# A change to a kernel

A Trainium2 kernel in raw Bass. Each change is traced through the code before it is run; then its result is given, and at the end why.

## The inputs

From the reference program:

~~~python
kernel_name = 'mk_gnn_ffn_d1_gnn_r16_0338d9'
~~~

The reference program's inputs, by name, type and shape:

~~~text
x: float32 [625, 768]
src: int32 [20000]
dst: int32 [20000]
L0_gnn_W1: float32 [768, 1024]
L0_gnn_a_src1: float32 [4, 256]
L0_gnn_a_dst1: float32 [4, 256]
L0_gnn_b1: float32 [1024]
L0_gnn_g1: float32 [1024]
L0_gnn_be1: float32 [1024]
L0_gnn_Wr1: float32 [768, 1024]
L0_gnn_br1: float32 [1024]
L0_gnn_W2: float32 [1024, 768]
L0_gnn_a_src2: float32 [1, 768]
L0_gnn_a_dst2: float32 [1, 768]
L0_gnn_b2: float32 [768]
L0_gnn_g2: float32 [768]
L0_gnn_be2: float32 [768]
L0_gnn_Wr2: float32 [1024, 768]
L0_gnn_br2: float32 [768]
L0_ffn_ln1_g: float32 [768]
L0_ffn_ln1_b: float32 [768]
L0_ffn_ln2_g: float32 [768]
L0_ffn_ln2_b: float32 [768]
L0_ffn_Wq: float32 [12, 768, 64]
L0_ffn_Wk: float32 [12, 768, 64]
L0_ffn_Wv: float32 [12, 768, 64]
L0_ffn_Wp: float32 [768, 768]
L0_ffn_bp: float32 [768]
L0_ffn_Wg: float32 [768, 8]
L0_ffn_W1: float32 [8, 768, 3072]
L0_ffn_b1: float32 [8, 3072]
L0_ffn_W2: float32 [8, 3072, 768]
L0_ffn_b2: float32 [8, 768]
~~~

## The kernel

This version passes the check below. Parts that the changes do not touch are left out, as marked.

~~~python
from contextlib import ExitStack
import concourse.bass as bass
from concourse import mybir
F32, F16, I32, U32 = mybir.dt.float32, mybir.dt.float16, mybir.dt.int32, mybir.dt.uint32
ACT = mybir.ActivationFunctionType
ALU = mybir.AluOpType
AX_X = mybir.AxisListType.X
BIG = 1e30
BANK = 512
SLOT = 2 * BANK
SLOTS = 4
NORM_ORDER = (("res2", 0), ("res2", 1), ("hT", 0), ("res2", 2), ("V", 0), ("hT", 1), ("res2", 3), ("hT", 2),
              ("res2", 4), ("V", 1), ("hT", 3), ("V", 2), ("hT", 4), ("V", 3), ("V", 4))
def item_plan(T, HEADS, FH, FC):
    plan = [(("edges",), "D"), (("bounds",), "D")]
    plan += [(("x0T", t), "AD"[t % 2]) for t in range(T)]
    for t in range(T):
        plan += [(("xl1", t), "A"), (("count", t), "D")]
    for layer, heads in ((1, HEADS), (2, 1)):
        if layer == 2:
            for t in range(T + 1):
                if t < T:
# ... lines 23 to 49 left out
        if t < T:
            plan.append((("proj", t), "D"))
        if 2 <= t < T + 2:
            plan.append((("h2T", t - 2), "A"))
        if t >= 3:
            plan.append((("gate", t - 3), "A"))
    plan += [(("rank",), "D"), (("ids",), "D")]
    return plan
def gnn_moe_kernel(nc, x, src, dst, g_W1, g_as1, g_ad1, g_b1, g_g1, g_be1, g_Wr1, g_br1, g_W2, g_as2, g_ad2,
                   g_b2, g_g2, g_be2, g_Wr2, g_br2, ln1_g, ln1_b, ln2_g, ln2_b, Wq, Wk, Wv, Wp, bp, Wg,
                   W1, b1, W2, b2, out):
    N, D = x.shape
    NE = src.shape[0]
    P = 125
    T = N // P
    HEADS, HID = g_as1.shape
    HC = HEADS * HID
    FH, _, HS = Wq.shape
    E, _, DF = W1.shape
    KD, KH = D // 128, HC // 128
    FC = FH * HS // 128
    G, J = 40, NE // (40 * P)
    assert T * P == N and G * J * P == NE and FC * 128 == FH * HS and HS == 64
    SCALE = float(D) ** -0.5
    EPS = 1e-5
    PP, NP = P + 1, N + 1
    C, CW = 6, DF // 6
    CK = CW // 128
    assert CW == BANK and C % 2 == 0
    BR = 128
    NB = T + E - 1
    assert BR * T >= N
    plan = item_plan(T, HEADS, FH, FC)
# ... lines 83 to 86 left out
    n2_dram = nc.dram_tensor("token_rows", [N, D], F32, kind="Internal").ap()
    total_dram = nc.dram_tensor("total_rows", [N, D], F32, kind="Internal").ap()
    NOWHERE = 2048
    assert N < NOWHERE
    with ExitStack() as ctx:
        def sem(name):
            return ctx.enter_context(nc.semaphore(name))
        SW = 6144
        area = ctx.enter_context(nc.sbuf_tensor("area", [128, 6 * SW], F32))
        TW, XW, CWD = KH * (N + 1), T * D, T * N
        low = ctx.enter_context(nc.sbuf_tensor("low", [128, TW + 2 * XW + CWD], F32))
        psum = ctx.enter_context(nc.psum_tensor("psum", [128, SLOTS * SLOT], F32))
        def A(slot, at, n, parts=128):
            return area[0:parts, slot * SW + at:slot * SW + at + n]
        def v3(ap, a):
            return ap.rearrange("p (a b) -> p a b", a=a)
        T_ = low[:, 0:TW]
        X_ = low[0:P, TW:TW + XW]
        S_ = low[0:P, TW + XW:TW + 2 * XW]
        C_ = low[0:P, TW + 2 * XW:TW + 2 * XW + CWD]
# ... lines 107 to 114 left out
        def parts(slot, n):
            return [A(slot, q * n // 2, n // 2).bitcast(F16) for q in range(2)]
        SCALE_UP = 64.0
# ... lines 118 to 120 left out
        AHEAD_G = 4
# ... lines 122 to 143 left out
        OT = [v3(T_[:, q * KD * (N + 1) // 2:(q + 1) * KD * (N + 1) // 2].bitcast(F16), KD) for q in range(2)]
        hT = [v3(A(4, q * KD * (N + 1) // 2, KD * (N + 1) // 2).bitcast(F16), KD) for q in range(2)]
        assert KD * (N + 1) <= KD * D and T == 5
        QW, KW = T * 64, FC * NP // 2
# ... lines 148 to 150 left out
        QT = [[v3(q_places[2 * h + part].bitcast(F16), T) for part in range(2)] for h in range(FH)]
        KT = [v3(A(3, part * KW, KW).bitcast(F16), FC) for part in range(2)]
        Vt = [v3(A(2, part * T * D // 2, T * D // 2, P).bitcast(F16), T) for part in range(2)]
        O = v3(A(0, 0, T * D, P), T)
# ... lines 155 to 158 left out
        ROWS = 5
# ... lines 160 to 170 left out
        RING = 6
# ... lines 172 to 174 left out
        xt = T_[:, 0:D]
        turned = v3(xt, KD)
        at_t = [D]
        def carve(n):
            at_t[0] += n
            assert at_t[0] <= 4400
            return T_[:, at_t[0] - n:at_t[0]]
        ht = [v3(carve(D // 2).bitcast(F16), KD) for _ in range(2)]
        hid = [carve(CW) for _ in range(2)]
        hidT = [[v3(carve(CW // 2).bitcast(F16), CK) for _ in range(2)] for _ in range(2)]
        UNITS = [(w, c, q) for s in range(1, C + 2) for w, c in ((1, s - 1), (2, s - 2)) if 0 <= c < C
                 for q in range(2)]
        U = len(UNITS)
        unit_of = {key: u for u, key in enumerate(UNITS)}
        assert U % RING == 0
        def unit_parts(u):
            w, c, q = UNITS[u]
            n = (KD if w == 1 else CK) // 2
            return [part[:, q * n:(q + 1) * n, :] for part in (w1_s if w == 1 else w2_s)[c]]
        def raw_view(u):
            return v3(raw[u % RING], (KD if UNITS[u][0] == 1 else CK) // 2)
        smalls = ctx.enter_context(nc.sbuf_tensor("smalls", [128, 528], F32))
        carved = [0]
        def small(parts, *shape, dt=F32):
            n = 1
            for k in shape:
                n *= k
            v = smalls[0:parts, carved[0]:carved[0] + n]
            carved[0] += n
            assert carved[0] <= 528
            if dt is not F32:
                v = v.bitcast(dt)
            return v3(v, shape[0]) if len(shape) == 2 else v
        ident, ones = small(128, 128), small(128, 128)
# ... lines 209 to 214 left out
        cols = small(128, 4, KD)
        wg_s = small(128, KD, E)
        token_id = small(P, T)
# ... lines 218 to 224 left out
        at2 = [5120]
        def scratch(parts, *shape):
            n = shape[0] * (shape[1] if len(shape) == 2 else 1)
            v = A(2, at2[0], n, parts)
            at2[0] += n
            assert at2[0] <= SW
            return v3(v, shape[0]) if len(shape) == 2 else v
        lg, sel, cum = scratch(P, T, E), scratch(P, T, E), scratch(P, T + 1, E)
# ... lines 233 to 236 left out
        before = A(3, 2 * KW + N + D, PP // 2, P).bitcast(F16)[:, 0:P]
        ones16 = scratch(P, PP // 2).bitcast(F16)[:, 0:P]
        sel16 = v3(scratch(P, T * E // 2).bitcast(F16), T)
        reached, here = scratch(P, T, NB + 1), scratch(P, T, NB)
        first_rows, row_in, block_of = scratch(P, NB + 1), scratch(P, T), scratch(P, T)
        iota128 = scratch(P, 64).bitcast(F16)
        here16 = v3(scratch(P, T * NB // 2).bitcast(F16), T)
        ids_f = scratch(128, NB)
        row_hot = v3(A(2, 0, T * 64, P).bitcast(F16), T)
        b2_parts = T_[0:112, 3760:3760 + D // 2].bitcast(F16)
        ids_all = T_[:, 3760 + D // 2:3760 + D // 2 + NB + 3].bitcast(U32)
        ids_now, ids_next = (T_[:, k:k + 1].bitcast(U32) for k in (3760 + D // 2 + NB + 3, 3760 + D // 2 + NB + 4))
        assert KD * (N + 1) <= 3760 and 3760 + D // 2 + NB + 5 <= 4400
        b1_parts = T_[0:112, 4400:4400 + CW // 2].bitcast(F16)
        b1_pick = T_[0:112, 4400 + CW // 2:4400 + CW // 2 + E * C // 2].bitcast(F16)
        x_in = [sem(f"x_in{t}") for t in range(T)]
        edges_in, rows1_in, rows2_in = sem("edges_in"), sem("rows1_in"), sem("rows2_in")
        arows1_in, arows2_in, x2_in, small_in = sem("arows1_in"), sem("arows2_in"), sem("x2_in"), sem("small_in")
        w1g_in, wr1g_in, w2g_in, wr2g_in = sem("w1g_in"), sem("wr1g_in"), sem("w2g_in"), sem("wr2g_in")
        wq_in, wk_in, wv_in, wp_in, late_in = sem("wq_in"), sem("wk_in"), sem("wv_in"), sem("wp_in"), sem("late_in")
        consts = sem("consts")
        made = sem("made")
        act_emptied, dve_emptied = sem("act_emptied"), sem("dve_emptied")
        step = sem("step")
# ... lines 261 to 284 left out
        hthi_ok = sem("hthi_ok")
        turned_ok = sem("turned_ok")
        xt_in, xt_used, xtT, ht_ok = sem("xt_in"), sem("xt_used"), sem("xtT"), sem("ht_ok")
        hid_mm, hid_cp, hid_tr, hid_relu, hid_used = (sem(n) for n in ("hid_mm", "hid_cp", "hid_tr", "hid_relu", "hid_used"))
        hidhi_ok = sem("hidhi_ok")
        y_cp, y_out, rest_in = sem("y_cp"), sem("y_out"), sem("rest_in")
        go = sem("go")
        spots_ok, ids_ok, ids_copied = sem("spots_ok"), sem("ids_ok"), sem("ids_copied")
        sel_ok = sem("sel_ok")
        def place(name, n=SLOT, parts=128):
            s = item[name] % SLOTS
            return psum[0:parts, s * SLOT:s * SLOT + n]
        def free(pe, name):
            if item[name] >= SLOTS:
                who, n = emptied[item[name] - SLOTS]
                pe.wait_ge(act_emptied if who == "A" else dve_emptied, n)
        def done(eng, name):
            eng.wait_ge(made, item[name] + 1)
        def was_emptied(eng, name):
            who, n = emptied[item[name]]
            eng.wait_ge(act_emptied if who == "A" else dve_emptied, n)
        def tview(name, k, n, parts=128):
            return v3(place(name, k * 128, parts), k)[:, :, 0:n]
        def bcast(row, parts):
            return bass.AP(tensor=row.tensor, offset=row.offset, ap=[[0, parts], [1, row.shape[0]]])
        def spread(ap, shape, keep):
            steps = [[0, shape[1]], [0, shape[2]]]
            steps[keep - 1] = [1, shape[keep]]
            return bass.AP(tensor=ap.tensor, offset=ap.offset, ap=[[ap.ap[0][0], shape[0]], *steps])
        PARTS = ((0, 0), (0, 1), (1, 0))
        LATE = 16 * (3 + 2 * C + 2)
        ROWS_OUT = 32 * T
        def wait_split(eng, a, u, back_=0):
            eng.wait_ge(low_ok, a * U + (1 + back_) * U + u + 1)
        def wait_chunk(eng, a, w, c):
            wait_split(eng, a, unit_of[w, c, 1])
        HALVES = (slice(0, 64), slice(64, 128))
        AHEAD, PER_STEP = 3, U // (C + 2)
        assert U % (C + 2) == 0
        def slice_(convert, a, b, k):
            for u in range(k * PER_STEP, (k + 1) * PER_STEP):
                convert(a, b, u)
        EARLY = 2 * PER_STEP
        def expert_blocks(eng, convert, converted, first_tokens, block_steps, block_end):
            blocks = eng.value_load(nblocks[0:1, 0:1], min_val=1, max_val=NB)
            first_tokens(0)
            for u in range(converted, AHEAD * PER_STEP):
                convert(0, 0, u)
            with eng.Fori(0, blocks) as b:
                e = eng.value_load(tab[0:1, 0, bass.ds(b, 1)], min_val=0, max_val=E - 1)
                a = eng.value_load(tab[0:1, 1, bass.ds(b, 1)], min_val=0, max_val=E - 1)
                is_first = eng.value_load(tab[0:1, 2, bass.ds(b, 1)], min_val=0, max_val=1)
                new_next = eng.value_load(tab[0:1, 3, bass.ds(b, 1)], min_val=0, max_val=1)
                SPLIT = C + 2 - AHEAD
                with eng.If(is_first > 0):
                    for s_ in range(SPLIT):
                        block_steps(b, e, s_)
                        slice_(convert, a, b, s_ + AHEAD)
                with eng.Else():
                    for s_ in range(SPLIT):
                        block_steps(b, e, s_)
                with eng.If(new_next > 0):
                    for s_ in range(SPLIT, C + 2):
                        block_steps(b, e, s_)
                        slice_(convert, a + 1, b + 1, s_ - SPLIT)
                with eng.Else():
                    for s_ in range(SPLIT, C + 2):
                        block_steps(b, e, s_)
                block_end(b)
# ... lines 354 to 380 left out
            def load_heads(whole, W, signal):
                for k in range(KD):
                    sp.dma_start(v3(whole, KD)[:, k, :].rearrange("p (h s) -> p h s", h=FH),
                                 W[:, k * 128:(k + 1) * 128, :].rearrange("h p s -> p h s")).then_inc(signal, 16)
# ... lines 385 to 403 left out
            def load_unit(e, u):
                w, c, q = UNITS[u]
                if w == 1:
                    half_chunk = W1[e, q * D // 2:(q + 1) * D // 2, c * CW:(c + 1) * CW]
                else:
                    half_chunk = W2[e, c * CW + q * CW // 2:c * CW + (q + 1) * CW // 2, :]
                sp.dma_start(raw_view(u), half_chunk.rearrange("a (k p) n -> p (a k) n", p=128))\
                    .then_inc(raw_in[u % RING], 16)
# ... lines 412 to 441 left out
        def _(pool):
            n = [0]
            def link(ins):
                n[0] += 1
                ins.then_inc(pstep, 1)
                pool.wait_ge(pstep, n[0])
# ... lines 448 to 463 left out
            def inverse_root(t0, t1):
                norms[0] += 1
                pool.wait_ge(var_ok, norms[0])
                link(pool.tensor_scalar(rstd[:, t0:t1], mv[:, t0:t1, 1], EPS, None, ALU.add))
                pool.tensor_tensor(rstd[:, t0:t1], rstd[:, t0:t1], half[:, t0:t1], ALU.pow).then_inc(rstd_ok, 1)
            for t in range(T):
                inverse_root(t, t + 1)
            def split(loaded, n, whole, high_low):
                pool.wait_ge(loaded, n)
                link(pool.tensor_scalar(whole, whole, SCALE_UP, None, ALU.mult))
                link(pool.tensor_copy(high_low[0], whole))
                pool.tensor_tensor(high_low[1], whole, high_low[0], ALU.subtract).then_inc(weights_split, 1)
# ... lines 476 to 490 left out
            def inverse_root_twice(t):
                norms[0] += 1
                pool.wait_ge(var_ok, norms[0])
                var, once, twice, square = mv[:, t, 1:2], rstd[:, t:t + 1], rstd_twice[:, t:t + 1], scale_square[:, t:t + 1]
                link(pool.tensor_scalar(once, var, EPS, None, ALU.add))
                link(pool.tensor_tensor(once, once, half[:, t:t + 1], ALU.pow))
                link(pool.tensor_tensor(square, once, once, ALU.mult))
                link(pool.tensor_tensor(square, square, var, ALU.mult))
                link(pool.tensor_scalar(square, square, EPS, None, ALU.add))
                link(pool.tensor_tensor(square, square, half[:, t:t + 1], ALU.pow))
                pool.tensor_tensor(twice, once, square, ALU.mult).then_inc(rstd_ok, 1)
# ... lines 502 to 516 left out
            link(pool.memset(zero8, 0.0))
            link(pool.memset(least8, 0.0))
            link(pool.memset(least8[:, 0:1], -1.0))
            link(pool.memset(tab, 0))
            link(pool.iota(token_id, pattern=[[P, T]], base=-NOWHERE, channel_multiplier=1,
                           allow_small_or_imprecise_dtypes=True))
            link(pool.iota(first_rows, pattern=[[BR, NB + 1]], base=0, channel_multiplier=0,
                           allow_small_or_imprecise_dtypes=True))
            link(pool.iota(iota128, pattern=[[1, 128]], base=0, channel_multiplier=0,
                           allow_small_or_imprecise_dtypes=True))
            link(pool.iota(block_no, pattern=[[1, NB]], base=0, channel_multiplier=0, allow_small_or_imprecise_dtypes=True))
            link(pool.iota(iota8, pattern=[[1, E]], base=0, channel_multiplier=0, allow_small_or_imprecise_dtypes=True))
            pool.iota(desc8, pattern=[[-1, E]], base=E, channel_multiplier=0,
# ... lines 530 to 543 left out
            link(pool.memset(y_o, 0.0))
            def fetch_tokens(column, copies):
                pool.tensor_copy(ids_next, column).then_inc(ids_copied, 1)
                pool.wait_ge(ids_copied, copies)
                pool.sem_inc(go, 1)
                pool.indirect_dma_start(xt, None, n2_dram, bass.IndirectOffsetOnAxis(ap=ids_next, axis=0),
                                        bounds_check=N - 1, oob_is_err=False).then_inc(xt_in, 16)
            def fetch_rest(column, copies):
                pool.tensor_copy(ids_now, column).then_inc(ids_copied, 1)
                pool.wait_ge(ids_copied, copies)
                pool.sem_inc(go, 1)
                pool.indirect_dma_start(y_o, None, total_dram, bass.IndirectOffsetOnAxis(ap=ids_now, axis=0),
                                        bounds_check=N - 1, oob_is_err=False).then_inc(rest_in, 16)
            def send_rows():
                pool.indirect_dma_start(out, bass.IndirectOffsetOnAxis(ap=ids_now, axis=0), y_o, None,
                                        bounds_check=N - 1, oob_is_err=False).then_inc(y_out, 16)
            pool.wait_ge(n2_out, ROWS_OUT)
            pool.wait_ge(ids_ok, 1)
            fetch_tokens(ids_all[:, 1:2], 1)
            pool.wait_ge(routed, 1)
            blocks = pool.value_load(nblocks[0:1, 0:1], min_val=1, max_val=NB)
            pool.wait_ge(total_out, ROWS_OUT)
            pool.wait_ge(ht_ok, 1)
            fetch_tokens(ids_all[:, 2:3], 2)
            with pool.Fori(0, blocks) as b:
                pool.wait_ge(y_cp, b + 1)
                pool.sem_inc(go, 1)
                send_rows()
                pool.wait_ge(y_out, b * 16 + 16)
                pool.sem_inc(go, 1)
                fetch_rest(ids_all[:, bass.ds(b + 1, 1)], b * 2 + 3)
                pool.wait_ge(ht_ok, b + 2)
                pool.sem_inc(go, 1)
                fetch_tokens(ids_all[:, bass.ds(b + 3, 1)], b * 2 + 4)
            blocks = pool.value_load(nblocks[0:1, 0:1], min_val=1, max_val=NB)
            pool.wait_ge(y_cp, blocks + 1)
            pool.sem_inc(go, 1)
            send_rows()
            pool.wait_ge(y_out, blocks * 16 + 16)
            pool.sem_inc(go, 1)
            pool.wait_ge(xt_in, blocks * 16 + 32)
            pool.sem_inc(go, 1)
        @block.scalar
        def _(act):
            last = [-1]
            def emptied_by(name, ins):
                assert plan[item[name]][1] == "A" and item[name] > last[0]
                last[0] = item[name]
                ins.then_inc(act_emptied, 1)
            def copy(name, dst, src):
                done(act, name)
                emptied_by(name, act.activation(dst, src, ACT.Copy))
# ... lines 596 to 599 left out
            def no_edge(d):
                act.wait_ge(counted, d + 1)
                act.activation(absent[:, d, :], counts[:, d, :], ACT.Relu, scale=-BIG, bias=big).then_inc(absent_ok, 1)
            for d in range(T):
                lo = act.value_load(ri[0:1, 2 * d + 1:2 * d + 2], min_val=0, max_val=G - 1)
# ... lines 605 to 609 left out
                with act.Fori(0, groups) as i:
                    act.wait_ge(src_act_ready[d], i + 1)
                    act.activation(distance[:, 0:N], iota16[:, 0:N], ACT.Abs, scale=-1.0,
                                   bias=eT[:, 0, J - 1, bass.ds(lo + i, 1)]).then_inc(distance_ok[d], 1)
                    act.wait_ge(distance_ok[d], i + 2)
                    act.sem_inc(act_turn, 1)
                    act.wait_ge(oh_used[d], i + 1)
                    act.activation(oh_src[:, bass.ds(i % AHEAD_G * (J * NP) + (J - 1) * NP, N)], distance[:, 0:N],
                                   ACT.Relu, scale=-1.0, bias=ones[0:P, 0:1]).then_inc(src_act_ready[d], 1)
                copy(("xl1", d), xl1[:, d, :], place(("xl1", d), HC, P))
                if d >= 1:
                    no_edge(d - 1)
            no_edge(T - 1)
            def xl2_copy(t):
                done(act, ("xl2", t))
                emptied_by(("xl2", t), act.activation(xl2[:, t, :], place(("xl2", t), D, P), ACT.Copy, scale=1.0 / SCALE_UP))
            def graph_high(loaded, high_low):
                act.wait_ge(loaded, 16)
                act.activation(high_low[0], staged, ACT.Copy, scale=SCALE_UP).then_inc(g_high, 1)
# ... lines 629 to 643 left out
                    def probT_copy():
                        if i >= 4:
                            done(act, ("agg", layer, i - 4))
                        copy(("probT", layer, i - 2), probT[i % 2], tview(("probT", layer, i - 2), T, P, P))
                    def source_row(h):
                        copy(("src_row", layer, h), src_row[h % 2], place(("src_row", layer, h), N, P))
# ... lines 650 to 667 left out
            def V_high(t):
                done(act, ("V", t))
                act.activation(Vt[0][:, t, :], place(("V", t), D, P), ACT.Copy, scale=1.0 / SCALE_UP).then_inc(part_high, 1)
            def weights_high(loaded, whole, high_low):
                act.wait_ge(loaded, 16 * KD)
                act.activation(high_low[0], whole, ACT.Copy, scale=SCALE_UP).then_inc(w_high, 1)
# ... lines 674 to 676 left out
            def hT_high_part(t):
                done(act, ("hT", t))
                if t >= 2:
                    act.wait_ge(hT_low, t - 1)
                raw_ = v3(hT_raw[t % 2], KD)
                for k in range(KD):
                    ins = act.activation(raw_[:, k, :], tview(("hT", t), KD, P)[:, k, :],
                                         ACT.Identity, scale=cols[:, 0, k:k + 1], bias=cols[:, 1, k:k + 1])
                emptied_by(("hT", t), ins)
                was_emptied(act, ("hT", t))
                act.activation(hT[0][:, :, t * P:(t + 1) * P], raw_, ACT.Copy).then_inc(hT_high, 1)
# ... lines 688 to 704 left out
            for c in range(FC):
                done(act, ("KT", c))
                act.activation(KT[0][:, c, 0:N], place(("KT", c), N), ACT.Copy, scale=1.0 / SCALE_UP).then_inc(part_high, 1)
            n = T * FH
            act.wait_ge(zeroed, 2)
            for i in range(n + 3):
                if 2 <= i < n + 2:
# ... lines 712 to 715 left out
                    act.activation(attT[i % 2][0][:, 0:k, 0:P], tview(("attT", i - 2), k, P, P),
                                   ACT.Copy).then_inc(part_high, 1)
                if i < n:
                    was_emptied(act, ("score", i))
# ... lines 720 to 725 left out
            for t in range(T):
                done(act, ("OT", t))
                act.activation(OT[0][:, :, t * P:(t + 1) * P], tview(("OT", t), KD, P), ACT.Copy).then_inc(OT_high, 1)
            act.wait_ge(late_in, LATE)
            act.activation(b1_parts, b1_rows, ACT.Copy).then_inc(b1_high, 1)
            act.wait_ge(zeroed, 3)
            for p0 in (0, 64):
                ins = act.activation(b2_parts[p0:p0 + E], b2_rows[p0:p0 + E], ACT.Copy)
            ins.then_inc(b2_high, 1)
            def early_high(u):
                act.wait_ge(raw_in[u], 16)
                act.activation(unit_parts(u)[0], raw_view(u), ACT.Copy).then_inc(high_ok, 1)
            for u in (0, 1):
                early_high(u)
# ... lines 740 to 744 left out
                emptied_by(("h2T", t), ins)
                if t >= 1:
                    copy(("gate", t - 1), lg[:, t - 1, :], place(("gate", t - 1), E, P))
            copy(("gate", T - 1), lg[:, T - 1, :], place(("gate", T - 1), E, P))
            for u in range(2, EARLY):
                early_high(u)
            act.wait_ge(routed, 1)
            act.sem_inc(hid_cp, 2)
            def high_part(a, b, u):
                w, c, q = UNITS[u]
                if c == C - 1:
                    act.wait_ge(n2_out, ROWS_OUT)
                if c == 2:
                    was_emptied(act, ("ids",))
                act.wait_ge(raw_in[u % RING], a * (U // RING * 16) + (u // RING + 1) * 16)
                act.wait_ge(hid_mm if w == 1 else hid_used, b * C + (c + 1))
                act.activation(unit_parts(u)[0], raw_view(u), ACT.Copy).then_inc(high_ok, 1)
            def tokens_high(b):
                act.wait_ge(turned_ok, b + 1)
                act.wait_ge(hid_mm, b * C + C)
                act.activation(ht[0], turned, ACT.Copy).then_inc(hthi_ok, 1)
            def block_steps(b, e, s_):
                if s_ < C:
                    act.wait_ge(hid_mm, b * C + (C + s_ + 1))
                    act.wait_ge(hid_tr, b * C + (s_ + 1))
                    act.activation(hid[s_ % 2], psum[:, (s_ % 2) * BANK:(s_ % 2 + 1) * BANK],
                                   ACT.Relu).then_inc(hid_cp, 1)
                if 1 <= s_ <= C:
                    c = s_ - 1
                    act.wait_ge(hid_tr, b * C + (c + 3))
                    act.wait_ge(hid_used, b * C + (C + c - 1))
                    act.activation(hidT[c % 2][0], v3(psum[:, (2 + c % 2) * BANK:(3 + c % 2) * BANK], CK),
                                   ACT.Copy).then_inc(hidhi_ok, 1)
                if s_ == C:
                    tokens_high(b + 1)
            def block_end(b):
                pass
            expert_blocks(act, high_part, EARLY, tokens_high, block_steps, block_end)
        @block.vector
        def _(dve):
            n = [0]
            def link(ins):
                n[0] += 1
                ins.then_inc(step, 1)
                dve.wait_ge(step, n[0])
            last = [-1]
            def emptied_by(name, ins):
                assert plan[item[name]][1] == "D" and item[name] > last[0]
                last[0] = item[name]
                ins.then_inc(dve_emptied, 1)
            norms = [0]
            def moments(view, width, t0=0, t1=T):
                for t in range(t0, t1):
                    for q in range(2):
                        ins = dve.bn_stats(stats[:, t, 6 * q:6 * q + 6], view[:, t, q * width // 2:(q + 1) * width // 2])
                link(ins)
                for t in range(t0, t1):
                    ins = dve.bn_aggr(mv[:, t, :], stats[:, t, :])
                ins.then_inc(var_ok, 1)
                norms[0] += 1
            def variance(view, width, t0=0, t1=T):
                moments(view, width, t0, t1)
                dve.wait_ge(rstd_ok, norms[0])
            def normal(out_, in_, t):
                return dve.tensor_scalar(out_, in_, mv[:, t, 0:1], rstd[:, t:t + 1], ALU.subtract, ALU.mult)
# ... lines 810 to 821 left out
            done(dve, ("edges",))
            dve.tensor_reduce(vm, place(("edges",))[0:2 * T, BANK:BANK + G], AX_X, ALU.max).then_inc(bounds_v, 1)
            emptied_by(("edges",), dve.tensor_copy(
                eT[:, :, :, 0:G], place(("edges",), 2 * J * G, P).rearrange("p (a j g) -> p a j g", a=2, j=J)))
# ... lines 826 to 834 left out
            def x0T_copy(t):
                if plan[item["x0T", t]][1] == "D":
                    done(dve, ("x0T", t))
                    emptied_by(("x0T", t), dve.tensor_copy(aT6[:, :, t * P:(t + 1) * P], tview(("x0T", t), KD, P)))
# ... lines 839 to 848 left out
            def attention_values(layer, t, heads, width, xl, rows):
                was_emptied(dve, (f"xl{layer}", t))
                for h in range(heads):
                    for q, (row, a, sign) in enumerate(zip(rows, (a_src, a_dst), (1.0, -1.0))):
                        junk = TW + (2 * h + q) * width
                        ins = dve.tensor_tensor_reduce(low[0:P, junk:junk + width], xl[:, t, h * width:(h + 1) * width],
                                                       row[:, h * width:(h + 1) * width], sign, 0.0, ALU.mult,
                                                       ALU.add, a[:, t, h:h + 1])
                link(ins)
# ... lines 858 to 880 left out
            def source_diagonals(layer, h):
                if (layer, h) != (1, 0):
                    done(dve, ("src_row", *((layer, h - 1) if h else (1, HEADS - 1))))
                for t in range(T):
                    ins = dve.tensor_scalar(diag_src[:, t * P:(t + 1) * P], ident[0:P, 0:P], a_src[:, t, h:h + 1],
                                            None, ALU.mult)
                ins.then_inc(row_ok, 1)
# ... lines 888 to 927 left out
            def graph_low(n, high_low):
                dve.wait_ge(g_high, n)
                dve.scalar_tensor_tensor(out=high_low[1], in0=staged, scalar=SCALE_UP, in1=high_low[0], op0=ALU.mult,
                                         op1=ALU.subtract).then_inc(g_low, 1)
# ... lines 932 to 951 left out
            def normal2(t):
                dve.wait_ge(rstd_ok, first_norm + t + 1)
                normal(agg2[:, t, :], agg2[:, t, :], t).then_inc(epi_a, 1)
            def behind2(t):
                if t >= 1:
                    normal2(t - 1)
                was_emptied(dve, ("agg", 2, t))
                moments(agg2, D, t, t + 1)
            graph_attention(2, 1, D, agg2, row2["b2"], behind2)
            normal2(T - 1)
            def weights_low(n, whole, high_low):
                dve.wait_ge(w_high, n)
                dve.scalar_tensor_tensor(out=high_low[1], in0=whole, scalar=SCALE_UP, in1=high_low[0], op0=ALU.mult,
                                         op1=ALU.subtract).then_inc(w_low, 1)
            def hT_lows(t):
                dve.wait_ge(hT_high, t + 1)
                columns = slice(t * P, (t + 1) * P)
                dve.tensor_tensor(hT[1][:, :, columns], v3(hT_raw[t % 2], KD), hT[0][:, :, columns],
                                  ALU.subtract).then_inc(hT_low, 1)
# ... lines 971 to 986 left out
            def V_low(t):
                dve.wait_ge(part_high, t + 1)
                emptied_by(("V", t), dve.scalar_tensor_tensor(
                    out=Vt[1][:, t, :], in0=place(("V", t), D, P), scalar=1.0 / SCALE_UP, in1=Vt[0][:, t, :],
                    op0=ALU.mult, op1=ALU.subtract))
# ... lines 992 to 1061 left out
            dve.tensor_tensor(b1_parts[64:112], b1_rows[64:112], b1_parts[64:112], ALU.subtract).then_inc(b1_ok, 1)
            dve.tensor_tensor(b1_pick, ident[0:112, 0:E * C], ident[0:112, 64:112], ALU.add).then_inc(b1_ok, 1)
            dve.sem_inc(low_ok, U)
            def low_part(a, b, u):
                high_, low_ = unit_parts(u)
                dve.wait_ge(high_ok, a * U + (u + 1))
                dve.tensor_tensor(low_, raw_view(u), high_, ALU.subtract).then_inc(low_ok, 1)
# ... lines 1069 to 1081 left out
            was_emptied(dve, ("gate", T - 1))
            def by_token(ap, n=E):
                return bass.AP(tensor=ap.tensor, offset=ap.offset, ap=[ap.ap[0], [1, T], [0, n]])
            link(dve.tensor_reduce(tmx, lg, AX_X, ALU.max))
            link(dve.tensor_tensor(sel, lg, by_token(tmx), ALU.is_equal))
            link(dve.tensor_tensor(sel, sel, spread(desc8, (P, T, E), 2), ALU.mult))
            link(dve.tensor_reduce(tmx, sel, AX_X, ALU.max))
            dve.tensor_tensor(sel16, sel, by_token(tmx), ALU.is_equal).then_inc(sel_ok, 1)
            dve.tensor_tensor(sel, sel, by_token(tmx), ALU.is_equal).then_inc(sel_ok, 1)
            done(dve, ("rank",))
            emptied_by(("rank",), dve.tensor_copy(cum, v3(place(("rank",), (T + 1) * E, P), T + 1)))
            was_emptied(dve, ("rank",))
            number = cum[:, T, :]
            link(dve.tensor_tensor(nblk, number, least8, ALU.is_gt))
            for q in range(1, T):
                link(dve.scalar_tensor_tensor(out=nblk, in0=number, scalar=float(q * BR), in1=nblk,
                                              op0=ALU.is_gt, op1=ALU.add))
            link(dve.tensor_scalar(active, nblk, 0.0, None, ALU.is_gt))
            link(dve.tensor_tensor_scan(nblk_sum, nblk, zero8, 0.0, ALU.add, ALU.add))
            link(dve.tensor_tensor_scan(active_sum, active, zero8, 0.0, ALU.add, ALU.add))
            link(dve.tensor_tensor(start, nblk_sum, nblk, ALU.subtract))
            link(dve.tensor_tensor(order, active_sum, active, ALU.subtract))
            link(dve.tensor_scalar(base8, start, float(BR), None, ALU.mult))
            for t in range(T):
                link(dve.tensor_tensor(cum[:, t, :], cum[:, t, :], base8, ALU.add))
                link(dve.tensor_tensor_reduce(junk8, cum[:, t, :], sel[:, t, :], 1.0, 0.0, ALU.mult, ALU.add,
                                              pos_f[:, t:t + 1]))
            link(dve.tensor_tensor(reached, by_token(pos_f, NB + 1), spread(first_rows, (P, T, NB + 1), 2), ALU.is_ge))
            link(dve.tensor_reduce(block_of, reached[:, :, 1:NB + 1], AX_X, ALU.add))
            link(dve.scalar_tensor_tensor(out=row_in, in0=block_of, scalar=float(-BR), in1=pos_f, op0=ALU.mult, op1=ALU.add))
            for t in range(T):
                dve.tensor_scalar(row_hot[:, t, :], iota128, row_in[:, t:t + 1], None, ALU.is_equal)
            link(dve.tensor_tensor(here, reached[:, :, 0:NB], reached[:, :, 1:NB + 1], ALU.subtract))
            dve.tensor_tensor(here16, here, by_token(token_id, NB), ALU.mult).then_inc(spots_ok, 1)
            def over(ap, keep):
                return spread(ap, (1, NB, E), keep)
            link(dve.tensor_tensor(match, over(block_no, 1), over(start, 2), ALU.is_ge))
# ... lines 1119 to 1121 left out
            emptied_by(("ids",), dve.tensor_scalar(ids_f, place(("ids",), NB), float(NOWHERE), None, ALU.add))
            was_emptied(dve, ("ids",))
            dve.tensor_copy(ids_all[:, 1:NB + 1], ids_f).then_inc(ids_ok, 1)
            for q, what in enumerate((iota8, order)):
                link(dve.tensor_tensor(prod, match, over(what, 2), ALU.mult))
# ... lines 1127 to 1135 left out
            dve.sem_inc(hid_relu, 2)
            def turn_in(b):
                dve.wait_ge(xt_used, b + 1)
                for k in range(KD):
                    ins = dve.tensor_scalar(turned[:, k, :], psum[:, 6 * BANK + k * BR:6 * BANK + (k + 1) * BR],
                                            cols[:, 2, k:k + 1], cols[:, 3, k:k + 1], ALU.mult, ALU.add)
                ins.then_inc(turned_ok, 1)
            def tokens_low(b):
                dve.wait_ge(hthi_ok, b + 1)
                dve.tensor_tensor(ht[1], turned, ht[0], ALU.subtract).then_inc(ht_ok, 1)
            def first_tokens(b):
                turn_in(b)
                tokens_low(b)
            def block_steps(b, e, s_):
                if s_ == 3:
                    turn_in(b + 1)
                if 1 <= s_ <= C:
                    c = s_ - 1
                    dve.wait_ge(hidhi_ok, b * C + (c + 1))
                    dve.tensor_tensor(hidT[c % 2][1], v3(psum[:, (2 + c % 2) * BANK:(3 + c % 2) * BANK], CK),
                                      hidT[c % 2][0], ALU.subtract).then_inc(hid_relu, 1)
                    if c == C - 1:
                        tokens_low(b + 1)
            def block_end(b):
                dve.wait_ge(hid_used, b * C + 2 * C)
                dve.wait_ge(rest_in, b * 16 + 16)
                dve.tensor_tensor(v3(y_o, 2), v3(psum[:, 4 * BANK:6 * BANK], 2)[:, :, 0:D // 2], v3(y_o, 2),
                                  ALU.add).then_inc(y_cp, 1)
            dve.sem_inc(y_cp, 1)
            expert_blocks(dve, low_part, 2, first_tokens, block_steps, block_end)
        @block.tensor
        def _(pe):
            def turn(name, k, tile):
                free(pe, name)
                w = tile.shape[-1] // k
                parts = tile.shape[0]
                for q in range(k):
                    ins = pe.transpose(place(name)[0:w, q * 128:q * 128 + parts], tile[:, q * w:(q + 1) * w],
                                       ident[0:parts, 0:parts])
                ins.then_inc(made, 1)
            def product(name, k, left, right, width, parts):
                free(pe, name)
                at = 0
                while at < width:
                    w = min(BANK, width - at)
                    for q in range(k):
                        ins = pe.matmul(place(name)[0:parts, at:at + w], left(q), right(q)[:, at:at + w],
                                        start=(q == 0), stop=(q == k - 1))
                    at += w
                ins.then_inc(made, 1)
            pe.wait_ge(bounds_v, 1)
            out_e = place(("edges",))
            for a in range(2):
                for j in range(J):
                    pe.transpose(out_e[0:P, (a * J + j) * G:(a * J + j + 1) * G], edge_f[:, a, P * j:P * j + P],
                                 ident[0:G, 0:G])
            pe.transpose(out_e[0:2 * T, BANK:BANK + G], v_b, ident[0:G, 0:G]).then_inc(made, 1)
            pe.wait_ge(bounds_v, 2)
            pe.transpose(place(("bounds",))[0:1, 0:2 * T], vm, ident[0:2 * T, 0:2 * T]).then_inc(made, 1)
            for t in range(T):
                pe.wait_ge(ln_done["x0"], t + 1)
# ... lines 1197 to 1243 left out
            def by_h1(name, t, high_low):
                product((name, t), 3 * KH, lambda k: h1T[PARTS[k % 3][0]][:, k // 3, t * P:(t + 1) * P],
                        lambda k: v3(high_low[PARTS[k % 3][1]], KH)[:, k // 3, :], D, P)
# ... lines 1247 to 1266 left out
            def turned_product(name, c, high_low):
                product((name, c), 3 * KD,
                        lambda k: v3(high_low[PARTS[k % 3][0]], KD)[:, k // 3, c * 128:(c + 1) * 128],
                        lambda k: hT[PARTS[k % 3][1]][:, k // 3, 0:N], N, 128)
# ... lines 1271 to 1279 left out
            def turn_scores(name, k, tile):
                free(pe, name)
                for q in range(k):
                    w = 128 if q < k - 1 else P
                    ins = pe.transpose(place(name)[0:w, q * 128:q * 128 + P], tile[:, q * P:q * P + w], ident[0:P, 0:P])
                ins.then_inc(made, 1)
            for i in range(n_ + 3):
                if i < n_:
# ... lines 1288 to 1307 left out
            for t in range(T + 3):
# ... lines 1309 to 1314 left out
                if t >= 3:
                    was_emptied(pe, ("h2T", t - 3))
                    product(("gate", t - 3), KD, lambda k: h2T[:, k, (t - 3) * P:(t - 2) * P], lambda k: wg_s[:, k, :], E, P)
            pe.wait_ge(sel_ok, 1)
            free(pe, ("rank",))
            for t in range(T + 1):
                for q in range(min(t + 1, T)):
                    ins = pe.matmul(place(("rank",))[0:P, t * E:(t + 1) * E],
                                    before if q == t else ones16, sel16[:, q, :],
                                    start=(q == 0), stop=(q == min(t, T - 1)))
            ins.then_inc(made, 1)
            free(pe, ("ids",))
            pe.wait_ge(spots_ok, 1)
            for t in range(T):
                ins = pe.matmul(place(("ids",), NB), row_hot[:, t, :], here16[:, t, :], start=(t == 0), stop=(t == T - 1))
            ins.then_inc(made, 1)
            pe.wait_ge(routed, 1)
            blocks = pe.value_load(nblocks[0:1, 0:1], min_val=1, max_val=NB)
            pe.sem_inc(hid_tr, 2)
            pe.sem_inc(hid_mm, C)
            pe.sem_inc(hid_used, C)
            def turn_tokens(b):
                pe.wait_ge(xt_in, b * 16 + 16)
                for k in range(KD):
                    ins = pe.transpose(psum[:, 6 * BANK + k * BR:6 * BANK + (k + 1) * BR],
                                       xt[:, k * 128:(k + 1) * 128], ident)
                ins.then_inc(xt_used, 1)
            turn_tokens(0)
            pe.wait_ge(b1_ok, 3)
            with pe.Fori(0, blocks) as b:
                e = pe.value_load(tab[0:1, 0, bass.ds(b, 1)], min_val=0, max_val=E - 1)
                a = pe.value_load(tab[0:1, 1, bass.ds(b, 1)], min_val=0, max_val=E - 1)
                def first_product(c):
                    if c == 0:
# ... lines 1349 to 1359 left out
                def turn_hidden(c):
                    pe.wait_ge(hid_cp, b * C + (c + 3))
                    pe.wait_ge(hid_relu, b * C + (c + 1))
                    for j in range(CK):
                        ins = pe.transpose(psum[:, (2 + c % 2) * BANK + j * BR:(2 + c % 2) * BANK + (j + 1) * BR],
                                           hid[c % 2][:, j * 128:(j + 1) * 128], ident)
                    ins.then_inc(hid_tr, 1)
# ... lines 1367 to 1393 left out
_INS = ['x', 'src', 'dst', 'L0_gnn_W1', 'L0_gnn_a_src1', 'L0_gnn_a_dst1', 'L0_gnn_b1', 'L0_gnn_g1', 'L0_gnn_be1',
# ... lines 1395 to 1398 left out
_OUTS = [((625, 768), 'float32')]
def kernel(**inputs):
# ... lines 1401 to 1406 left out
    for name in _INS:
        a = _np.ascontiguousarray(inputs[name])
        arrays[f"in_{name}_dram"] = a
        args.append(nc.dram_tensor(f"in_{name}_dram", a.shape, _mybir.dt.from_np(a.dtype), kind="ExternalInput").ap())
    for i, (shape, dtype) in enumerate(_OUTS):
        dt = _mybir.dt.from_np(_np.dtype(dtype))
        args.append(nc.dram_tensor(f"out_{i}_dram", shape, dt, kind="ExternalOutput").ap())
# ... lines 1414 to 1418 left out
~~~

## The check

Each version is built for the chip and then run in the instruction-level simulator with its race detector on. The run must end, and the outputs must be finite and agree with the reference within bounds. A version can fail by a data race, a semaphore race, a deadlock, NaN or inf, wrong values, a read of memory that it has not written, or a refusal by the build. The simulator fills memory that was never written with NaN and refuses most reads of bytes that still belong to an earlier tile. The race detector takes semaphore waits and drains, with what follows from them, as order. Queue order serves between TensorE's matmuls and transposes, except in the row-tile case below; on another engine it does not order a compute instruction's write after an earlier compute instruction's read, whatever the distance. It also counts as data races, when nothing orders them, two engines on one PSUM bank and 32-partition quadrant, reads included; two matmuls from different row tiles of one tiling mode into one bank and quadrant; and two Pool instructions in which different Q7 cores both read or both write the same 16 partitions, the cores being counted from each operand's start partition. A wait on an engine's compute instruction covers its earlier compute instructions. Most reads of SBUF or PSUM bytes last written under another tensor's name are refused, padding included.

## Change 1, to the kernel above

~~~diff
--- before.py
+++ after.py
@@ -53,7 +53,7 @@
             plan.append((("h2T", t - 2), "A"))
         if t >= 3:
             plan.append((("gate", t - 3), "A"))
-    plan += [(("rank",), "D"), (("ids",), "D")]
+    plan += [(("rank",), "D"), (("ids0",), "D"), (("ids",), "D")]
     return plan
 def gnn_moe_kernel(nc, x, src, dst, g_W1, g_as1, g_ad1, g_b1, g_g1, g_be1, g_Wr1, g_br1, g_W2, g_as2, g_ad2,
                    g_b2, g_g2, g_be2, g_Wr2, g_br2, ln1_g, ln1_b, ln2_g, ln2_b, Wq, Wk, Wv, Wp, bp, Wg,
@@ -242,11 +242,14 @@
         iota128 = scratch(P, 64).bitcast(F16)
         here16 = v3(scratch(P, T * NB // 2).bitcast(F16), T)
         ids_f = scratch(128, NB)
-        row_hot = v3(A(2, 0, T * 64, P).bitcast(F16), T)
+        id16 = scratch(P, (T + 1) // 2).bitcast(F16)[:, 0:T]
+        far, spot0 = scratch(P, T), scratch(P, T)
+        row_hot, row_hot0 = (v3(A(2, q * T * 64, T * 64, P).bitcast(F16), T) for q in range(2))
         b2_parts = T_[0:112, 3760:3760 + D // 2].bitcast(F16)
         ids_all = T_[:, 3760 + D // 2:3760 + D // 2 + NB + 3].bitcast(U32)
-        ids_now, ids_next = (T_[:, k:k + 1].bitcast(U32) for k in (3760 + D // 2 + NB + 3, 3760 + D // 2 + NB + 4))
-        assert KD * (N + 1) <= 3760 and 3760 + D // 2 + NB + 5 <= 4400
+        ids_now, ids_next, ids_first = (T_[:, 3760 + D // 2 + NB + k:3760 + D // 2 + NB + k + 1].bitcast(U32)
+                                        for k in (3, 4, 5))
+        assert KD * (N + 1) <= 3760 and 3760 + D // 2 + NB + 6 <= 4400
         b1_parts = T_[0:112, 4400:4400 + CW // 2].bitcast(F16)
         b1_pick = T_[0:112, 4400 + CW // 2:4400 + CW // 2 + E * C // 2].bitcast(F16)
         x_in = [sem(f"x_in{t}") for t in range(T)]
@@ -289,6 +292,7 @@
         hidhi_ok = sem("hidhi_ok")
         y_cp, y_out, rest_in = sem("y_cp"), sem("y_out"), sem("rest_in")
         go = sem("go")
+        spots0_ok, ids0_ok = sem("spots0_ok"), sem("ids0_ok")
         spots_ok, ids_ok, ids_copied = sem("spots_ok"), sem("ids_ok"), sem("ids_copied")
         sel_ok = sem("sel_ok")
         def place(name, n=SLOT, parts=128):
@@ -327,7 +331,8 @@
         EARLY = 2 * PER_STEP
         def expert_blocks(eng, convert, converted, first_tokens, block_steps, block_end):
             blocks = eng.value_load(nblocks[0:1, 0:1], min_val=1, max_val=NB)
-            first_tokens(0)
+            if first_tokens:
+                first_tokens(0)
             for u in range(converted, AHEAD * PER_STEP):
                 convert(0, 0, u)
             with eng.Fori(0, blocks) as b:
@@ -520,6 +525,7 @@
             link(pool.memset(tab, 0))
             link(pool.iota(token_id, pattern=[[P, T]], base=-NOWHERE, channel_multiplier=1,
                            allow_small_or_imprecise_dtypes=True))
+            link(pool.tensor_copy(id16, token_id))
             link(pool.iota(first_rows, pattern=[[BR, NB + 1]], base=0, channel_multiplier=0,
                            allow_small_or_imprecise_dtypes=True))
             link(pool.iota(iota128, pattern=[[1, 128]], base=0, channel_multiplier=0,
@@ -558,23 +564,25 @@
                 pool.indirect_dma_start(out, bass.IndirectOffsetOnAxis(ap=ids_now, axis=0), y_o, None,
                                         bounds_check=N - 1, oob_is_err=False).then_inc(y_out, 16)
             pool.wait_ge(n2_out, ROWS_OUT)
+            pool.wait_ge(ids0_ok, 1)
+            pool.indirect_dma_start(xt, None, n2_dram, bass.IndirectOffsetOnAxis(ap=ids_first, axis=0),
+                                    bounds_check=N - 1, oob_is_err=False).then_inc(xt_in, 16)
             pool.wait_ge(ids_ok, 1)
-            fetch_tokens(ids_all[:, 1:2], 1)
             pool.wait_ge(routed, 1)
             blocks = pool.value_load(nblocks[0:1, 0:1], min_val=1, max_val=NB)
             pool.wait_ge(total_out, ROWS_OUT)
             pool.wait_ge(ht_ok, 1)
-            fetch_tokens(ids_all[:, 2:3], 2)
+            fetch_tokens(ids_all[:, 2:3], 1)
             with pool.Fori(0, blocks) as b:
                 pool.wait_ge(y_cp, b + 1)
                 pool.sem_inc(go, 1)
                 send_rows()
                 pool.wait_ge(y_out, b * 16 + 16)
                 pool.sem_inc(go, 1)
-                fetch_rest(ids_all[:, bass.ds(b + 1, 1)], b * 2 + 3)
+                fetch_rest(ids_all[:, bass.ds(b + 1, 1)], b * 2 + 2)
                 pool.wait_ge(ht_ok, b + 2)
                 pool.sem_inc(go, 1)
-                fetch_tokens(ids_all[:, bass.ds(b + 3, 1)], b * 2 + 4)
+                fetch_tokens(ids_all[:, bass.ds(b + 3, 1)], b * 2 + 3)
             blocks = pool.value_load(nblocks[0:1, 0:1], min_val=1, max_val=NB)
             pool.wait_ge(y_cp, blocks + 1)
             pool.sem_inc(go, 1)
@@ -748,6 +756,13 @@
             copy(("gate", T - 1), lg[:, T - 1, :], place(("gate", T - 1), E, P))
             for u in range(2, EARLY):
                 early_high(u)
+            act.wait_ge(xt_used, 1)
+            for k in range(KD):
+                ins = act.activation(turned[:, k, :], psum[:, 6 * BANK + k * BR:6 * BANK + (k + 1) * BR],
+                                     ACT.Identity, scale=cols[:, 2, k:k + 1], bias=cols[:, 3, k:k + 1])
+            ins.then_inc(turned_ok, 1)
+            act.wait_ge(turned_ok, 1)
+            act.activation(ht[0], turned, ACT.Copy).then_inc(hthi_ok, 1)
             act.wait_ge(routed, 1)
             act.sem_inc(hid_cp, 2)
             def high_part(a, b, u):
@@ -779,7 +794,7 @@
                     tokens_high(b + 1)
             def block_end(b):
                 pass
-            expert_blocks(act, high_part, EARLY, tokens_high, block_steps, block_end)
+            expert_blocks(act, high_part, EARLY, None, block_steps, block_end)
         @block.vector
         def _(dve):
             n = [0]
@@ -1088,9 +1103,14 @@
             link(dve.tensor_reduce(tmx, sel, AX_X, ALU.max))
             dve.tensor_tensor(sel16, sel, by_token(tmx), ALU.is_equal).then_inc(sel_ok, 1)
             dve.tensor_tensor(sel, sel, by_token(tmx), ALU.is_equal).then_inc(sel_ok, 1)
+            link(dve.tensor_scalar(far, sel[:, :, 0], -2.0 * NOWHERE, 2.0 * NOWHERE, ALU.mult, ALU.add))
             done(dve, ("rank",))
             emptied_by(("rank",), dve.tensor_copy(cum, v3(place(("rank",), (T + 1) * E, P), T + 1)))
             was_emptied(dve, ("rank",))
+            link(dve.tensor_tensor(spot0, cum[:, 0:T, 0], far, ALU.add))
+            for t in range(T):
+                ins = dve.tensor_scalar(row_hot0[:, t, :], iota128, spot0[:, t:t + 1], None, ALU.is_equal)
+            ins.then_inc(spots0_ok, 1)
             number = cum[:, T, :]
             link(dve.tensor_tensor(nblk, number, least8, ALU.is_gt))
             for q in range(1, T):
@@ -1102,6 +1122,11 @@
             link(dve.tensor_tensor(start, nblk_sum, nblk, ALU.subtract))
             link(dve.tensor_tensor(order, active_sum, active, ALU.subtract))
             link(dve.tensor_scalar(base8, start, float(BR), None, ALU.mult))
+            done(dve, ("ids0",))
+            ins = dve.tensor_scalar(ids_first, place(("ids0",), 1), float(NOWHERE), None, ALU.add)
+            emptied_by(("ids0",), ins)
+            was_emptied(dve, ("ids0",))
+            dve.sem_inc(ids0_ok, 1)
             for t in range(T):
                 link(dve.tensor_tensor(cum[:, t, :], cum[:, t, :], base8, ALU.add))
                 link(dve.tensor_tensor_reduce(junk8, cum[:, t, :], sel[:, t, :], 1.0, 0.0, ALU.mult, ALU.add,
@@ -1143,9 +1168,6 @@
             def tokens_low(b):
                 dve.wait_ge(hthi_ok, b + 1)
                 dve.tensor_tensor(ht[1], turned, ht[0], ALU.subtract).then_inc(ht_ok, 1)
-            def first_tokens(b):
-                turn_in(b)
-                tokens_low(b)
             def block_steps(b, e, s_):
                 if s_ == 3:
                     turn_in(b + 1)
@@ -1162,7 +1184,7 @@
                 dve.tensor_tensor(v3(y_o, 2), v3(psum[:, 4 * BANK:6 * BANK], 2)[:, :, 0:D // 2], v3(y_o, 2),
                                   ALU.add).then_inc(y_cp, 1)
             dve.sem_inc(y_cp, 1)
-            expert_blocks(dve, low_part, 2, first_tokens, block_steps, block_end)
+            expert_blocks(dve, low_part, 2, tokens_low, block_steps, block_end)
         @block.tensor
         def _(pe):
             def turn(name, k, tile):
@@ -1323,6 +1345,18 @@
                                     before if q == t else ones16, sel16[:, q, :],
                                     start=(q == 0), stop=(q == min(t, T - 1)))
             ins.then_inc(made, 1)
+            free(pe, ("ids0",))
+            pe.wait_ge(spots0_ok, 1)
+            for t in range(T):
+                ins = pe.matmul(place(("ids0",), 1), row_hot0[:, t, :], id16[:, t:t + 1], start=(t == 0), stop=(t == T - 1))
+            ins.then_inc(made, 1)
+            def turn_tokens(b):
+                pe.wait_ge(xt_in, b * 16 + 16)
+                for k in range(KD):
+                    ins = pe.transpose(psum[:, 6 * BANK + k * BR:6 * BANK + (k + 1) * BR],
+                                       xt[:, k * 128:(k + 1) * 128], ident)
+                ins.then_inc(xt_used, 1)
+            turn_tokens(0)
             free(pe, ("ids",))
             pe.wait_ge(spots_ok, 1)
             for t in range(T):
@@ -1333,13 +1367,6 @@
             pe.sem_inc(hid_tr, 2)
             pe.sem_inc(hid_mm, C)
             pe.sem_inc(hid_used, C)
-            def turn_tokens(b):
-                pe.wait_ge(xt_in, b * 16 + 16)
-                for k in range(KD):
-                    ins = pe.transpose(psum[:, 6 * BANK + k * BR:6 * BANK + (k + 1) * BR],
-                                       xt[:, k * 128:(k + 1) * 128], ident)
-                ins.then_inc(xt_used, 1)
-            turn_tokens(0)
             pe.wait_ge(b1_ok, 3)
             with pe.Fori(0, blocks) as b:
                 e = pe.value_load(tab[0:1, 0, bass.ds(b, 1)], min_val=0, max_val=E - 1)
~~~

### Trace

1. The diff, in order.
 - `item_plan`: inserts `("ids0",)` between rank and ids.
 - Buffers: adds `id16`, `far` and `spot0` in area slot 2 scratch, `row_hot0` after `row_hot`, and `ids_first` in `T_`.
 - Semaphores: adds `spots0_ok` and `ids0_ok`. `first_tokens` becomes optional.
 - Pool: adds the `id16` copy, makes a direct first gather from `ids_first`, and lowers the `ids_copied` targets by one.
 - ACT: makes the first `turned` and `ht[0]`.
 - DVE: adds `far`, `spot0`, `row_hot0` and `ids_first`, and drops `turn_in(0)`.
 - PE: adds the `ids0` matmuls and moves `turn_tokens(0)` before the ids product.

2. Plan and PSUM. With L items, gate(T-1), rank, ids0 and ids have indices L-4 to L-1, so they take four different slots. `turn_tokens(0)` writes columns 3072 to 3839, banks 6 and 7, which is slot 3. Could a live item be there? It waits on `xt_in` 16, which follows `ids0_ok`, which follows the emptying of gate, rank and ids0 on DVE's chain. Those three are safe. If ids fell in slot 3, its matmuls could overwrite the transposes while ACT reads them, because `free(pe, ("ids",))` names only item L-5. The parity depends on unprinted lines of `item_plan`; this stays open and is not used.

3. Space and positions. `ids_first` is at column 3760+384+12+5 = 4161, below 4400, where `b1_parts` starts. `id16` takes 3 words, `far` and `spot0` take 5 each, so growth is 13 words under the scratch assert. `row_hot0` covers words 320 to 639 of slot 2, old `Vt` bytes whose readers precede gate. ACT's `c == 2` conversion waits for ids to be emptied, which follows PE's ids0 reads.

4. Values. `token_id` runs from -2048 to -1424, all exact in fp16. `far` is 0 for a token of expert 0 and 4096 otherwise. `spot0` is then the rank 0, 1, 2 and so on, or at least 4096, and matches `iota128` only in 0 to 127. A filled row gives token-2048+2048; an empty row gives 2048, which the bounds check skips. Expert 0's base is 0, so this equals block 0 when expert 0 has tokens. If it had none, block 0 would belong to a later expert. The draw is not printed, so this is a small value risk.

5. Operands. The ids0 matmul takes fp16 `[125,128]` and `[125,1]` into a `[128,1]` fp32 PSUM tile. `ids_first` is a VectorE write to SBUF at a 4-byte dtype from one PSUM input. All are legal. Pool writes `id16` before `desc8`, which DVE needs before `sel`, and `spots0_ok` carries that order to PE.

6. Pool counts. The fetch before the loop waits for `ids_copied` 1. Trip b=0 waits for 2 and 3, trip 1 for 4 and 5, and trip b for 2b+2 and 2b+3. These match the copies issued. The first gather reads `ids_first` after `ids0_ok`, incremented after `was_emptied(dve, ("ids0",))`, so the write has completed. It writes `xt` over `OT` only after `n2_out` reaches `ROWS_OUT`, and the projections are then finished.

7. First tokens. ACT waits `xt_used` 1, writes `turned` over `xt`, increments `turned_ok`, waits for 1, then writes `ht[0]` and increments `hthi_ok`. DVE's `tokens_low(0)` waits for `hthi_ok` 1 and makes `ht_ok` 1, and Pool overwrites `xt` only after that. Can ACT's and DVE's increments of `turned_ok` be confused? DVE's first, in `turn_in(1)`, comes after its wait on `hthi_ok`, so they are ordered. PE's second transpose needs `xt_in` 32, issued after `ht_ok` 1, so banks 6 and 7 are free of ACT's read.

8. Deadlock. PE now stops at `xt_in` 16 before ids. That needs ids0 from PE itself, already made, then DVE's `ids0_ok`, then Pool. DVE reaches ids0 with only rank and ids0 behind it, and waits for ids later. ACT waits for `xt_used` where it formerly waited for `turned_ok` before converting further units. No cycle appears.

9. DVE neighbours of `far`. The preceding line is `dve.tensor_tensor(sel, sel, by_token(tmx), ALU.is_equal).then_inc(sel_ok, 1)`, which writes `sel`. The next is `link(dve.tensor_scalar(far, sel[:, :, 0], ...))`, which reads it. Is there a wait on the `sel` write? `link` waits only after its own instruction. DVE has no `wait_ge(sel_ok, 2)` here, and `done(dve, ("rank",))` comes after `far`.

10. Does anything else order that pair? The link on `tmx` precedes both `sel16` and `sel`. In the former code the first later read of `sel` stood in the `cum` loop, past many links that cover the write. The new reader is adjacent. The Trainium skill's VectorE page states that the DRAIN after a DVE op does not make a same-engine read after write safe, and that a semaphore removes the stale read. The surrounding code links its other dependent pairs. One point weakens certainty: `sel16` reads `sel` and the next line overwrites it with no wait in the passing version. That is a write after a read, however, and does not show that a read after a write is accepted.

11. The other new pairs: `far` to `spot0` is linked, `spot0` to `row_hot0` is linked, and `cum` is waited for through `was_emptied(dve, ("rank",))`. `spots0_ok` sits on the last of five `row_hot0` writes, which covers the earlier ones. `sel16` to PE still goes through `sel_ok`.

12. Weighing. The unordered read of `sel` by `far` stands on every schedule and is met before ids0 is formed. The slot parity and an empty expert 0 are only possible and come later. The forecast is a data race on `sel`, with doubt left by the tolerated in-place write beside it.

Verdict before the run: it fails with a data race (chance of passing: 32 in 100).

### Result

The version failed with a data race.

~~~text
RaceCondition: Single-core race (core 0)
READ(area) without proper synchronization with prior op WRITE(area) which is DVE instruction #998, but this READ is only synchronized with DVE instructions through #996.
Prior Instruction I-4132 : DVE TensorTensor out=[dt.float32@area_set+17448:[[36864, 125], [1, 40]]] in=[dt.float32@area_set+17448:[[36864, 125], [1, 40]], dt.float32@area_set+17536:[[36864, 125], [1, 5], [0, 8]]] op=AluOpType.is_equal  update:S[sel_ok]++1
Current Instruction I-4133 : DVE TensorScalarPtr out=[dt.float32@area_set+18234:[[36864, 125], [1, 5]]] in=[dt.float32@area_set+17448:[[36864, 125], [8, 5]], -4096, 4096] op0=AluOpType.mult reverse0=False op1=AluOpType.add reverse1=False apply_transpose=False is_tensor_scalar_addr=False is_scalar_tensor_tensor=False is_tensor_tensor_scan=False negate_second_output=False  update:S[step]++1
~~~

## Trying a fix

Steps 9 and 10 found this. I-4132, DVE #998, is the in-place `sel` write at 17448; I-4133 is `far` at 18234 reading it, ordered only through #996, the `tmx` reduce. The repair needs a wait on that write: its second `sel_ok` increment serves.

~~~diff
--- before.py
+++ after.py
@@ -1104,4 +1104,5 @@
             dve.tensor_tensor(sel16, sel, by_token(tmx), ALU.is_equal).then_inc(sel_ok, 1)
             dve.tensor_tensor(sel, sel, by_token(tmx), ALU.is_equal).then_inc(sel_ok, 1)
+            dve.wait_ge(sel_ok, 2)
             link(dve.tensor_scalar(far, sel[:, :, 0], -2.0 * NOWHERE, 2.0 * NOWHERE, ALU.mult, ALU.add))
             done(dve, ("rank",))
~~~

`sel16` and `sel` give the two increments, both issued before the wait, so it completes and `far` reads finished bytes. No increment or space is added. The later new pairs already have links or waits. Hidden faults remain possible: the slot of `ids` beside banks 6 and 7, an empty expert 0, or a cycle through `n2_out`, on which PE now depends before ids. Those rest on left-out lines, so a pass is likely but not sure. Chance of passing: 75 in 100.

The patched version passed the check.

The pass confirms that the `sel` write lacked a wait and that 2 increments of `sel_ok` supply it, though the patched version was not run on a chip. This cures the fault and keeps the whole change. The forecast guessed at left-out lines for `ids` and `n2_out`. "an empty expert 0" is no risk and rests on printed lines: `link(pool.memset(least8[:, 0:1], -1.0))` always gives expert 0 a block.

## Why change 1 failed

The message finds no wait that covers the write of `sel` before `far` reads it. The Trainium skill's VectorE page agrees that queue order and the DRAIN do not make such an adjacent DVE read safe. Before the change, `was_emptied(dve, ("rank",))` and many links stood before the next reader of `sel`.

The page measures such stale reads on trn2. For a token of expert 0, a stale 8 from `desc8` makes `far` 8 × (-4096) + 4096 = -28672, so block 0's first gather misses it (not run).

The trace in hindsight. Steps 9 and 10 decided it.

Step 4 is false in "If it had none, block 0 would belong to a later expert", and step 12 repeats it as "an empty expert 0". The -1.0 in `least8` makes 0 > -1 true in `nblk`, so expert 0 always owns block 0, with its start at 0.

Step 2 left the slot of `ids` open because of unprinted plan lines. The patched version passes with the same plan, so the check found no conflict there. That pass also shows that the checker accepts the in-place `sel` write after `sel16`; it settles nothing for the chip.

To carry over. When a new DVE instruction reads what an earlier one wrote, look for a wait or an explicit drain before the read from which the write's completion follows, for example a wait on that write or on a DVE compute instruction after it. A `link` around the reader waits too late, and waits further down protected only the old readers.
